# Four layers of shifted-window attention and MLP over image tokens

A Trainium2 kernel in raw Bass, and a series of changes to it. Each change is traced through the code, then its result is given.

The kernel holds each group of four images in SBUF as 128 window pairs, with room for a second group in `x`, and runs four layers over each of four groups, with 32 quads of four pairs per layer. The sync queue loads tokens and masks, the tensor engine does projections, scores, transposes and products, the scalar engine does exponentials, gelu and PSUM copies, and the vector and GpSimd engines do statistics, bias, softmax maxima and residuals. `quad_steps` runs each phase as a software pipeline in which different quads stand at different stages. PSUM is one tensor `ps` of eight banks, reused between attention and MLP. Explicit semaphores order the engines against each other: each stage's last instruction increments a counter, and the consumer waits for the counter value of its quad or pair.

## The inputs

The reference program's inputs, by name, type and shape:

~~~text
x: float32 [16, 56, 56, 96]
L0_conv_mask_matrix: float32 [1024, 1, 49, 49]
L0_conv_norm1_scale: float32 [96]
L0_conv_norm1_bias: float32 [96]
L0_conv_qkv_w: float32 [96, 288]
L0_conv_qkv_b: float32 [288]
L0_conv_rel_bias_table: float32 [169, 12]
L0_conv_proj_w: float32 [96, 96]
L0_conv_proj_b: float32 [96]
L0_conv_norm2_scale: float32 [96]
L0_conv_norm2_bias: float32 [96]
L0_conv_mlp_w1: float32 [96, 384]
L0_conv_mlp_b1: float32 [384]
L0_conv_mlp_w2: float32 [384, 96]
L0_conv_mlp_b2: float32 [96]
L1_conv_norm1_w: float32 [96]
L1_conv_norm1_b: float32 [96]
L1_conv_qkv_w: float32 [96, 288]
L1_conv_qkv_b: float32 [288]
L1_conv_rel_bias_table: float32 [169, 12]
L1_conv_proj_w: float32 [96, 96]
L1_conv_proj_b: float32 [96]
L1_conv_norm2_w: float32 [96]
L1_conv_norm2_b: float32 [96]
L1_conv_mlp_w1: float32 [96, 384]
L1_conv_mlp_b1: float32 [384]
L1_conv_mlp_w2: float32 [384, 96]
L1_conv_mlp_b2: float32 [96]
L2_conv_norm1_w: float32 [96]
L2_conv_norm1_b: float32 [96]
L2_conv_qkv_w: float32 [288, 96]
L2_conv_qkv_b: float32 [288]
L2_conv_rel_bias_table: float32 [169, 12]
L2_conv_proj_w: float32 [96, 96]
L2_conv_proj_b: float32 [96]
L2_conv_norm2_w: float32 [96]
L2_conv_norm2_b: float32 [96]
L2_conv_fc1_w: float32 [384, 96]
L2_conv_fc1_b: float32 [384]
L2_conv_fc2_w: float32 [96, 384]
L2_conv_fc2_b: float32 [96]
L3_conv_ln1_g: float32 [96]
L3_conv_ln1_b: float32 [96]
L3_conv_qkv_w: float32 [96, 288]
L3_conv_qkv_b: float32 [288]
L3_conv_proj_w: float32 [96, 96]
L3_conv_proj_b: float32 [96]
L3_conv_rpb_table: float32 [169, 4]
L3_conv_ln2_g: float32 [96]
L3_conv_ln2_b: float32 [96]
L3_conv_fc1_w: float32 [96, 384]
L3_conv_fc1_b: float32 [384]
L3_conv_ln3_g: float32 [384]
L3_conv_ln3_b: float32 [384]
L3_conv_fc2_w: float32 [384, 96]
L3_conv_fc2_b: float32 [96]
~~~

## The kernel

This version passes the check below. Parts that the changes do not touch are left out, as marked.

~~~python
import numpy as np
import concourse.bass as bass
from concourse import mybir
from contextlib import ExitStack
F32 = mybir.dt.float32
ALU = mybir.AluOpType
ACT = mybir.ActivationFunctionType
AX = mybir.AxisListType
B, H, W, C = 16, 56, 56, 96
WS, SHIFT = 7, 3
N = WS * WS
NWR = H // WS
PAIRS_IMG = NWR * NWR // 2
ROW2 = 64
TOK = ROW2 + WS * WS
PAIR = 2 * N
IMGS = 4
GROUPS = B // IMGS
NP = IMGS * PAIRS_IMG
QUAD = 4
NQ = NP // QUAD
HID = 4 * C
HC = HID // 128
LAYERS = 4
EPS = 1e-5
HEADS = [12, 12, 12, 4]
KEYROW = 4 * N
TABLE = 2 * WS - 1
P = 128
# ... lines 30 to 45 left out
    def __init__(self, index, count, offset=0, pairs=0, pair_count=None):
        self.base, self.count, self.offset = index, count, offset
        self.pairs, self.pair_count = pairs, pair_count
        self.static = isinstance(index, int)
    def __add__(self, d):
        return Unit(self.base, self.count, self.offset + d, self.pairs, self.pair_count)
    def __sub__(self, d):
        return self + -d
    def pair(self, d):
        return Unit(self.pairs, self.pair_count, self.offset * QUAD + d)
    @property
    def index(self):
        return self.base + self.offset
    @property
    def done(self):
        return self.count + self.offset + 1
def constants():
# ... lines 63 to 79 left out
    for v in range(4):
        m[0:N, v] = mask[2 * (v // 2)]
        m[ROW2:ROW2 + N, v] = mask[2 * (v // 2) + v % 2]
    c["mask4"] = m.reshape(P, 4 * N)
    return c
def build(nc, d, x_in, out):
    ctx = ExitStack()
    with ctx:
        def sb(name, shape):
            return ctx.enter_context(nc.sbuf_tensor(name, shape, F32))
        def sem(name):
            return ctx.enter_context(nc.semaphore(name))
        x = sb("x", [PAIR, 2 * NP, C])
        mask0 = sb("mask0", [TOK, 2, QUAD, N])
        mv = sb("mv", [PAIR, NP, 2])
        rstd = sb("rstd", [PAIR, NP])
        vpe = sb("vpe", [PAIR, NP])
        neghalf = sb("neghalf", [PAIR, QUAD])
        eps = sb("eps", [PAIR, QUAD])
        bst = sb("bst", [PAIR, 2, QUAD, 6])
        agg = sb("agg", [PAIR, 2, QUAD, 2])
        isum = sb("isum", [PAIR, IMGS])
        imean = sb("imean", [PAIR, IMGS])
        ident = sb("ident", [P, P])
        kmask = sb("kmask", [C, 2, 4])
        vmask = sb("vmask", [2 * N, 64])
        vones = sb("vones", [2 * N, 2])
        average = sb("average", [PAIR, PAIR])
        wqkv = sb("wqkv", [C + 1, LAYERS, 3 * C])
        wp = sb("wp", [C + 1, LAYERS, C])
        w1 = sb("w1", [C + 1, LAYERS, HID])
        w2 = sb("w2", [P, LAYERS, HC, C])
        c2 = sb("c2", [P, LAYERS, C])
        gb = sb("gb", [C, LAYERS, 4])
# ... lines 114 to 117 left out
        QT = sb("QT", [C, 2, QUAD, PAIR])
        room = sb("room", [P, 2 * QUAD * 2 * KEYROW])
        S = sb("S", [TOK, 2, 12 * N])
        mx = sb("mx", [TOK, 2, 12])
        PT = sb("PT", [PAIR, 2, 6, 2, N])
# ... lines 123 to 125 left out
        OT = sb("OT", [C + 1, QUAD, PAIR])
# ... lines 127 to 129 left out
        G = sb("G", [P, 2, HC, QUAD * PAIR])
# ... lines 131 to 134 left out
        gl = room[0:PAIR, 0:2 * QUAD * HID].rearrange("p (s j c) -> p s j c", s=2, j=QUAD)
        Vbd = Vroom[:, :].rearrange("p (s j w t n) -> p s j w t n", s=2, j=QUAD, w=2, t=6)
        Vbd3 = Vroom[:, 0:2 * QUAD * 2 * 100].rearrange("p (s j w t n) -> p s j w t n", s=2, j=QUAD, w=2, t=2)
        mask4 = G[:, 0, 0, 0:4 * N].rearrange("p (a b) -> p a b", a=4)
        ps = ctx.enter_context(nc.psum_tensor("ps", [P, 8, 512], F32))
        s_const = sem("const_loaded")
        s_braw = sem("bias_raw_loaded")
        s_braw0 = sem("first_bias_raw_loaded")
        s_bsec = sem("bias_raw_copied")
        s_tab = sem("bias_tables_ready")
        s_memset = sem("pads_set")
        s_x = sem("x_loaded")
        s_next = sem("next_group_loaded")
        s_out = sem("x_stored")
        s_fin = sem("group_finished")
        a_xn, a_t1, a_ht, a_v0, a_v0e, a_k, a_ke, a_q, a_qe, a_v2, a_v2e = (sem(n) for n in (
            "xn_ready", "xnT_done", "hT_ready", "v_first_done", "v_first_ready", "k_done", "k_ready",
            "q_done", "q_ready", "v_second_done", "v_second_ready"))
        a_mb, a_sc, a_bi, a_mx, a_sub, a_exp, a_pt, a_pte = (sem(n) for n in (
            "bias_masked", "scores_done", "biased", "max_ready", "sub_ready", "exp_ready", "PT_done", "PT_ready"))
        a_pv, a_rec, a_o, a_ot, a_ote, a_y, a_res = (sem(n) for n in (
            "pv_done", "recip_ready", "o_ready", "OT_done", "OT_ready", "y_done", "residual_done"))
        s_mask = [sem("mask_even_loaded"), sem("mask_odd_loaded")]
        s_ones = sem("output_pads_set")
        s_stand = sem("waits_held")
        (x_bn, x_agg, x_mv), (a_bn, a_agg, a_mv), (m_bn, m_agg, m_mv) = (
            [sem(f"{when}_{what}") for what in ("bn_stats_done", "bn_aggr_done", "mean_var_kept")]
            for when in ("load", "attention", "mlp"))
        s_chain = sem("norm_chain")
        s_nm = sem("norm_mean_ready")
        s_avg = sem("average_done")
        s_pow = sem("image_rstd_ready")
        s_ve = sem("token_var_eps_ready")
        s_rstd = sem("token_rstd_ready")
        m_xn, m_c2, m_t, m_h, m_w1, m_g, m_w2, m_res = (sem(n) for n in (
            "mlp_xn_ready", "mlp_bias_added", "mlp_xnT_done", "mlp_hT_ready", "mlp_w1_done",
            "mlp_gelu_ready", "mlp_w2_done", "mlp_residual_done"))
        l_w1, l_g, l_bn, l_mv, l_vp, l_pow, l_n, l_t, l_e = (sem(n) for n in (
            "ln3_w1_done", "ln3_gelu_ready", "ln3_bn_done", "ln3_mean_var", "ln3_var_eps", "ln3_rstd",
            "ln3_normed", "ln3_T_done", "ln3_T_ready"))
        block = ctx.enter_context(nc.Block())
        Sps = ps[0:TOK, 0:3, 0:KEYROW]
        PTps = ps[0:PAIR, 3:5, 0:3 * P].rearrange("p b (g q) -> p b g q", q=ROW2)
        O_BANK, Z_BANK, X_BANK = 5, 6, 7
        XTps = ps[0:C, X_BANK, 0:QUAD * PAIR]
        Vps = ps[0:PAIR, X_BANK, 0:4 * C]
        Kps = ps[0:C, Z_BANK, 0:QUAD * PAIR]
        OTps = ps[0:C, Z_BANK, 0:QUAD * P]
        Yps = ps[0:PAIR, Z_BANK, 0:QUAD * C]
        LAYER_WAITS = LAYERS * NP
        LAYER_QUADS = LAYERS * NQ
        RSTD_PHASES = 2 * LAYERS - 2
# ... lines 187 to 201 left out
        def outputs_of(nh):
            width = 2 * (C // nh) + 2
            return ps[0:TOK, O_BANK, 0:QUAD * width * nh // 2].rearrange("p (j b n) -> p j b n", j=QUAD, n=width)
        def stand(eng):
            eng.sem_inc(s_stand, 1)
        def waits(eng):
            def wait(s, p):
                if not (p.static and p.index < 0):
                    eng.wait_ge(s, p.done)
            return wait
        def runs():
            A = NWR
            for r in range(WS):
# ... lines 215 to 219 left out
                for a, row in rows:
                    for w in range(2):
                        for j in range(4):
# ... lines 223 to 226 left out
                            if w:
                                yield slice(q + cut, q + WS), a, j, row, (col + cut) % W
        def tokens(sp, g, store, s):
            dram = out if store else x_in
            rows_of = x[:, bass.ds((g % 2) * NP, NP), :].rearrange("p (a j) c -> p a j c", j=4)
            n = 0
            for q, a, j, row, col in runs():
                step = a.step or 1
                count = len(range(a.start, a.stop, step))
                far = bass.AP(dram.tensor, g * (IMGS * H * W * C) + (row * W + col) * C,
                              [[C, q.stop - q.start], [step * WS * W * C, count], [1, C]])
                near = rows_of[q, a, j, :]
                dst, src = (far, near) if store else (near, far)
                sp.dma_start(dst, src).then_inc(s, 16)
                n += 1
            return n
        def mask_quad(sp, g, q, slot):
            for w in range(2):
                src = bass.AP(d["L0_conv_mask_matrix"].tensor,
                              (g * NP + q * QUAD) * (2 * N * N) + w * N * N,
                              [[N, N], [2 * N * N, QUAD], [1, N]])
                sp.dma_start(mask0[ROW2 * w:ROW2 * w + N, slot, :, :], src).then_inc(s_mask[slot], 16)
        def mask_stream(sp, g):
            with sp.Fori(2, NQ, 2) as q:
                for j in range(2):
                    sp.wait_ge(a_mb, g * NP + q * QUAD + (j - 1) * QUAD)
                    mask_quad(sp, g, q + j, j)
        TOK_DMAS = len(list(runs()))
        LOADS = TOK_DMAS
        n_const = [0]
        def stage(l):
            return room[:, 12 * N * l:12 * N * l + HEADS[l] * N]
        def load_bias(eng, l, loaded):
            nh = HEADS[l]
            for r in range(WS):
                staged = stage(l)[WS * r:WS * (r + 1), :].rearrange("p (h a b) -> p h a b", h=nh, a=WS)
                for rk in range(WS):
                    src = bass.AP(d[names(l)["table"]].tensor, (r + rk) * TABLE,
                                  [[1, WS], [TABLE * TABLE, nh], [1, WS]])
                    eng.dma_start(staged[:, :, rk, :], src).then_inc(loaded, 16)
        @block.sync
        def _(sp):
            def load(dst, src):
                sp.dma_start(dst, src).then_inc(s_const, 16)
                n_const[0] += 16
            nc.disable_value_cache = True
# ... lines 273 to 277 left out
            for l in range(LAYERS):
                k = names(l)
                def row(name):
                    return d[k[name]].rearrange("(a n) -> a n", a=1)
                def col(name):
                    return d[k[name]].rearrange("(n a) -> n a", a=1)
                load(wqkv[0:C, l, :], d[k["wqkv"]])
# ... lines 285 to 302 left out
            with sp.Fori(1, GROUPS) as g:
                tokens(sp, g, False, s_x)
                sp.wait_ge(a_mb, g * NP)
                for q in range(2):
                    mask_quad(sp, g, q, q)
# ... lines 308 to 321 left out
        def _(pool):
# ... lines 323 to 335 left out
            for l in range(LAYERS):
                pool.dma_start(stage(l)[ROW2:ROW2 + N, :], stage(l)[0:N, :]).then_inc(s_bsec, 16)
            with pool.Fori(0, GROUPS) as g:
                xb = pool.snap((g % 2) * NP, min_val=0, max_val=NP)
                for l in range(LAYERS):
                    base = pool.snap(g * LAYER_QUADS + l * NQ)
                    mbase = base
                    def norm(k):
                        if l == 0:
                            pool.wait_ge(s_nm, g * 2 + k + 1)
                            pool.tensor_tensor(rstd[:, 0:IMGS], vpe[:, 0:IMGS], neghalf[:, 0:IMGS],
                                               ALU.pow).then_inc(s_pow, 1)
                    def token_rstd(first, phase):
                        count = (g * RSTD_PHASES + phase) * NQ
                        count = count + first.index // QUAD if first.static else pool.snap(count + first.index // QUAD)
                        four = bass.ds(first.index, QUAD)
                        pool.tensor_tensor(rstd[:, four], mv[:, four, 1], eps[:, :], ALU.add).then_inc(s_ve, 1)
                        pool.wait_ge(s_ve, count + 1)
                        stand(pool)
                        pool.tensor_tensor(rstd[:, four], rstd[:, four], neghalf[:, :], ALU.pow).then_inc(s_rstd, 1)
                    norm(0)
                    wait = waits(pool)
                    n = HEADS[l] * N
                    def masked(quad, j, s):
                        if s == 0:
                            loaded = (g * NQ + quad.index - j % 2 + 2) * 16
                            pool.wait_ge(s_mask[j % 2], loaded if quad.static else pool.snap(loaded))
                        masks_of = mask0[:, j % 2, s, :].unsqueeze(1).to_broadcast([TOK, 12, N])
                        pool.tensor_tensor(masked_bias[:, s % 2, :, :],
                                           bias[0][0:TOK, 0, :].rearrange("p (h k) -> p h k", k=N), masks_of,
                                           ALU.add).then_inc(a_mb, 1)
                    def attend(i, j, on):
                        for s in range(QUAD):
                            if l == 0 and s < 3 and on(0):
                                masked(i, j, s + 1)
                            if l == 0 and s == 3 and on(1):
                                masked(i + 1, j + 1, 0)
                            if on(0):
                                wait(a_mx, i.pair(s))
                                v = S[:, s % 2, 0:n].rearrange("p (h k) -> p h k", k=N)
                                m = mx[:, s % 2, 0:HEADS[l]].unsqueeze(2).to_broadcast([TOK, HEADS[l], N])
                                pool.tensor_tensor(v, v, m, ALU.subtract).then_inc(a_sub, 1)
                            if s == 0 and l > 0 and on(-3):
                                wait(a_mv, i - 3)
                                token_rstd(Unit((i - 3).index * QUAD, None), 2 * l - 1)
# ... lines 381 to 383 left out
                    def mlp(i, j0, on):
                        s = j0 % 2
                        if on(1):
                            p = i + 1
                            mwait(m_xn, p)
                            v = x[:, bass.ds(xb + p.index * QUAD, QUAD), :]
                            b = c2[0:PAIR, l, :].unsqueeze(1).to_broadcast([PAIR, QUAD, C])
                            pool.tensor_tensor(v, v, b, ALU.add).then_inc(m_c2, 1)
                        if l < LAYERS - 1 and on(-2):
                            mwait(m_mv, i - 2)
                            token_rstd(Unit((i - 2).index * QUAD, None), 2 * l)
                        if l == LAYERS - 1 and on(0):
                            pool.wait_ge(l_vp, g * NQ + i.index + 1)
                            pool.tensor_tensor(r3[:, s, :], vp3[:, s, :], neghalf[:, 0:QUAD],
                                               ALU.pow).then_inc(l_pow, 1)
                    quad_steps(pool, mbase, mlp)
        @block.scalar
        def _(act):
# ... lines 402 to 404 left out
            with act.Fori(0, GROUPS) as g:
                for l in range(LAYERS):
# ... lines 407 to 411 left out
                    def attend(i, j, on):
                        o = (j + 1) % 2
                        kind = 0 if nh == 12 else 1
                        def key_slot(a):
                            return act.activation(
                                Kbd[:, o, :, :, a, :].rearrange("p j w n -> p (j w) n"),
                                Kps.rearrange("p (g n) -> p g n", n=N), ACT.Copy, scale=kmask[:, kind, a:a + 1])
                        for s in range(QUAD):
                            e = (s + 1) % 2
                            prior = i.pair(s - 1)
                            has_prior = on(-1) if s == 0 else on(0)
                            if has_prior:
                                wait(a_sub, prior)
                                act.activation(S[:, e, 0:nh * N], S[:, e, 0:nh * N], ACT.Exp).then_inc(a_exp, 1)
                            if s == 1 and on(1):
                                wait(a_k, i + 1)
                                key_slot(0)
                                wait(a_q, i + 1)
                                act.activation(QT[:, o, :, :].rearrange("p j n -> p (j n)"), XTps, ACT.Copy,
                                               scale=float(C // nh) ** -0.5).then_inc(a_qe, 1)
                            if s == 2 and on(1):
                                key_slot(2)
                            if s == 3 and on(-1):
                                wait(a_ot, i - 1)
                                act.activation(OT[0:C, :, :].rearrange("p j (w n) -> p (j w) n", w=2),
                                               OTps.rearrange("p (g n) -> p g n", n=ROW2)[:, :, 0:N],
                                               ACT.Copy).then_inc(a_ote, 1)
                            if s == 3 and on(2):
                                wait(a_t1, i + 2)
                                act.activation(hT[0:C, :, :, :, :].rearrange("p j w a n -> p (j w) a n"),
                                               XTps.rearrange("p (g n) -> p g n", n=N).unsqueeze(2)
                                               .to_broadcast([C, 2 * QUAD, 2, N]), ACT.Identity, bias=gb[:, l, 1:2],
                                               scale=gb[:, l, 0:1]).then_inc(a_ht, 1)
                            if has_prior:
                                k = min(blocks, 3)
                                banks = blocks // k
                                wait(a_pt, prior)
                                act.activation(
                                    PT[:, e, 0:blocks, :, :].rearrange("p (b t) w n -> p b (t w) n", b=banks),
                                    PTps[:, 0:banks, 0:2 * k, 0:N], ACT.Copy).then_inc(a_pte, 1)
                            if s == 1 and on(1):
                                key_slot(1)
                            if s == 2 and on(1):
                                key_slot(3).then_inc(a_ke, 1)
# ... lines 456 to 458 left out
                    def mlp(i, j0, on):
                        s = j0 % 2
                        if on(1):
                            p, t = i + 1, (s + 1) % 2
                            mwait(m_t, p)
                            mwait(m_w1, p - 2)
                            act.activation(h4[0:C, t, :, :].rearrange("p a b -> p (a b)"),
                                           ps[0:C, t, 0:QUAD * PAIR], ACT.Identity,
                                           bias=gb[:, l, 3:4], scale=gb[:, l, 2:3]).then_inc(m_h, 1)
                        if on(0):
                            mwait(m_w1, i)
                            mwait(m_w2, i - 2)
                            func = ACT.Gelu_apprx_tanh if l == 0 else ACT.Gelu
                            act.activation(G[:, s, :, :], ps[:, 2:2 + HC, 0:QUAD * PAIR], func).then_inc(m_g, 1)
                    def mlp3(i, j0, on):
                        s = j0 % 2
# ... lines 475 to 489 left out
                        if on(2):
# ... lines 491 to 493 left out
                            act.activation(h4[0:C, s, :, :].rearrange("p a b -> p (a b)"),
                                           ps[0:C, 0, 0:QUAD * PAIR], ACT.Identity,
                                           bias=gb[:, l, 3:4], scale=gb[:, l, 2:3]).then_inc(m_h, 1)
                    quad_steps(act, mbase, mlp3 if l == LAYERS - 1 else mlp)
        @block.tensor
        def _(pe):
            pe.wait_ge(s_const, n_const[0])
            with pe.Fori(0, GROUPS) as g:
                for l in range(LAYERS):
                    base = pe.snap(g * LAYER_QUADS + l * NQ)
                    mbase = base
                    wait = waits(pe)
                    nh = HEADS[l]
                    blocks = nh // 2
                    Ops = outputs_of(nh)
                    def norm0(k):
                        for n in range(2):
                            pe.wait_ge(s_avg, g * 8 + 4 * k + 2 * n + 1)
                            pe.matmul(ps[0:PAIR, X_BANK, 0:IMGS], average[:, :], isum[:, :],
                                      start=True, stop=True).then_inc(s_avg, 1)
                    if l == 0:
                        norm0(0)
                    def attend(i, j, on):
                        t, o = j % 2, (j + 1) % 2
                        def project(dst, col, at):
                            return pe.matmul(dst.rearrange("p (g n) -> p g n", n=N), wqkv[:, l, col:col + C], at,
                                             start=True, stop=True)
                        def values(first):
                            for jj in range(2):
                                for w in range(2):
                                    twice = hT[:, first + jj, w, :, :].rearrange("p a n -> p (a n)")
                                    at = (2 * jj + w) * C
                                    last = pe.matmul(Vps[:, at:at + C], twice, wqkv[:, l, 2 * C:3 * C],
                                                     start=True, stop=True)
                            return last
                        tokens_of = hT[:, :, :, 0, :].rearrange("p j w n -> p (j w) n")
                        for s in range(QUAD):
                            e = (s + 1) % 2
                            prior, before = i.pair(s - 1), i.pair(s - 2)
                            if on(0):
                                if s == 0:
                                    wait(a_ke, i)
                                    wait(a_qe, i)
                                wait(a_bi, prior)
                                for k in range(3 if nh == 12 else 1):
                                    rows = slice(32 * k, 32 * (k + 1)) if nh == 12 else slice(0, C)
                                    for w in range(2):
                                        q = QT[rows, t, s, 0:ROW2] if w == 0 else QT[rows, t, s, N:PAIR]
                                        out = Sps[0:ROW2, k, :] if w == 0 else Sps[ROW2:TOK, k, :]
                                        last = pe.matmul(out, q, Kbd[rows, t, s, w, :, :].rearrange("p a n -> p (a n)"),
                                                         start=True, stop=True)
                                last.then_inc(a_sc, 1)
                            if s == 0 and on(-2):
                                wait(a_ote, i - 2)
                                for p in range(QUAD):
                                    last = pe.matmul(Yps[:, C * p:C * (p + 1)], OT[:, p, :], wp[:, l, :],
                                                     start=True, stop=True)
                                last.then_inc(a_y, 1)
                            if s == 0 and on(1):
                                wait(a_ht, i + 1)
                                values(0).then_inc(a_v0, 1)
                            if s == 1 and on(1):
                                wait(a_res, i - 2)
                                project(Kps, C, tokens_of).then_inc(a_k, 1)
                                wait(a_v0e, i + 1)
                                project(XTps, 0, tokens_of).then_inc(a_q, 1)
                            if s == 2 and on(1):
                                wait(a_qe, i + 1)
                                values(2).then_inc(a_v2, 1)
                            if s == 3 and on(-1):
                                wait(a_o, i - 1)
                                if on(1):
                                    wait(a_ke, i + 1)
                                for p in range(QUAD):
                                    last = pe.transpose(OTps[:, P * p:P * p + TOK], Ot[:, p, :], ident[0:TOK, 0:TOK])
                                last.then_inc(a_ot, 1)
                            if s == 3 and on(2):
                                wait(a_xn, i + 2)
                                if on(1):
                                    wait(a_v2e, i + 1)
                                for p in range(QUAD):
                                    last = pe.transpose(XTps[:, PAIR * p:PAIR * (p + 1)], xn[:, p, :],
                                                        ident[0:PAIR, 0:PAIR])
                                last.then_inc(a_t1, 1)
                            if on(-1) if s == 0 else on(0):
                                wait(a_exp, prior)
                                wait(a_pte, before)
                                for b in range(blocks):
                                    at = PTps[:, b // 3, 2 * (b % 3):2 * (b % 3) + 2, :]
                                    last = pe.transpose(at.rearrange("p w q -> p (w q)")[:, 0:TOK],
                                                        S[:, e, PAIR * b:PAIR * (b + 1)], ident[0:TOK, 0:TOK])
                                last.then_inc(a_pt, 1)
                            if on(-1) if s < 2 else on(0):
                                wait(a_pte, before)
                                p = (s + 2) % 4
                                if s == 2:
                                    wait(a_o, i - 1)
                                    wait(a_v0e, i)
                                if s == 0:
                                    wait(a_v2e, i - 1)
                                room_of = Vbd if nh == 12 else Vbd3
                                for b in range(blocks):
                                    for w in range(2):
                                        last = pe.matmul(Ops[ROW2 * w:ROW2 * w + N, p, b, :], PT[:, s % 2, b, w, :],
                                                         room_of[:, o if s < 2 else t, p, w, b, :],
                                                         start=True, stop=True)
                                if s == 1:
                                    last.then_inc(a_pv, 1)
                    quad_steps(pe, base, attend, 4)
                    if l == 0:
                        norm0(1)
                    mwait = waits(pe)
                    lbase = g * NQ
                    def second(p, t):
                        mwait(m_g, p)
                        mwait(m_res, p - 2)
                        for j in range(QUAD):
                            for c in range(HC):
                                last = pe.matmul(ps[0:PAIR, 6 + t, C * j:C * (j + 1)],
                                                 G[:, t, c, PAIR * j:PAIR * (j + 1)], w2[:, l, c, :],
                                                 start=(c == 0), stop=(c == HC - 1))
                        last.then_inc(m_w2, 1)
                    def first(p, t, bank):
                        mwait(m_xn, p)
                        for j in range(QUAD):
                            last = pe.transpose(ps[0:C, bank, PAIR * j:PAIR * (j + 1)], xn4[:, t, j, :], ident[0:PAIR, 0:PAIR])
                        last.then_inc(m_t, 1)
                    def mlp(i, j0, on):
                        s = j0 % 2
                        o = (s + 1) % 2
                        if on(1):
                            mwait(m_h, i - 1)
                            first(i + 1, o, o)
                        if on(0):
                            mwait(m_h, i)
                            mwait(m_g, i - 1)
                            for c in range(HC):
                                last = pe.matmul(
                                    ps[:, 2 + c, 0:QUAD * PAIR], w1[:, l, P * c:P * (c + 1)],
                                    h4[:, s, :, :].rearrange("p a q -> p (a q)"),
                                    start=True, stop=True)
                            last.then_inc(m_w1, 1)
                        if on(-1):
                            second(i - 1, o)
                    def mlp3(i, j0, on):
                        s = j0 % 2
                        o = (s + 1) % 2
                        if on(1):
                            p = i + 1
                            mwait(m_h, p)
                            for j in range(QUAD):
                                k = (lbase + p.index) * QUAD + j
                                if not (p.static and p.index * QUAD + j < 2):
                                    pe.wait_ge(l_g, k - 1)
                                last = pe.matmul(ps[0:PAIR, 1 + j % 2, 0:HID], h4[:, o, j, :], w1[:, l, :],
                                                 start=True, stop=True).then_inc(l_w1, 1)
                            pe.wait_ge(l_w1, (lbase + p.index + 1) * QUAD)
                            pe.sem_inc(m_w1, 1)
                        if on(0):
                            pe.wait_ge(l_n, lbase + i.index + 1)
                            mwait(m_g, i - 1)
                            for j in range(QUAD):
# ... lines 656 to 666 left out
        def _(dve):
# ... lines 668 to 686 left out
            dve.wait_ge(s_tab, LAYERS)
            def stats(u, half, at, n, t, bn):
                stand(dve)
                for j in range(n):
                    last = dve.bn_stats(bst[:, t, j, :], x[:, half + (at + j), :])
                last.then_inc(bn, 1)
            def aggregate(u, n, t, bn, ag):
                dve.wait_ge(bn, u.done)
                stand(dve)
                for j in range(n):
                    last = dve.bn_aggr(agg[:, t, j, :], bst[:, t, j, :])
                last.then_inc(ag, 1)
            def keep(u, at, n, t, ag, kept):
                dve.wait_ge(ag, u.done)
                dve.tensor_copy(mv[:, bass.ds(at, n), :], agg[:, t, 0:n, :]).then_inc(kept, 1)
            def all_stats(u, half, at, n, t, bn, ag, kept):
                stats(u, half, at, n, t, bn)
                aggregate(u, n, t, bn, ag)
                keep(u, at, n, t, ag, kept)
            dve.wait_ge(s_x, 16 * LOADS)
            def load_stats(i, j, on):
                if on(0):
                    stats(i, 0, i.index * QUAD, QUAD, j % 2, x_bn)
                if on(-1):
                    aggregate(i - 1, QUAD, (j + 1) % 2, x_bn, x_agg)
                    keep(i - 1, (i - 1).index * QUAD, QUAD, (j + 1) % 2, x_agg, x_mv)
            quad_steps(dve, 0, load_stats, 2)
            with dve.Fori(0, GROUPS) as g:
                xb = dve.snap((g % 2) * NP, min_val=0, max_val=NP)
                next_xb = dve.snap(((g + 1) % 2) * NP, min_val=0, max_val=NP)
                for l in range(LAYERS):
# ... lines 718 to 725 left out
                    def norm(k):
                        if l > 0:
                            dve.wait_ge(s_rstd, (g * RSTD_PHASES + 2 * l - 1 + k) * NQ)
                            stand(dve)
                            return
                        if k:
                            dve.wait_ge(a_mv, base + NQ)
                        else:
                            dve.wait_ge(x_mv, (g + 1) * NQ)
                        done = g * 2 + k
                        chain = g * 8 + 4 * k
# ... lines 737 to 741 left out
                        dve.wait_ge(s_avg, chain + 2)
                        dve.tensor_copy(imean[:, :], ps[0:PAIR, X_BANK, 0:IMGS]).then_inc(s_chain, 1)
                        dve.wait_ge(s_chain, ch + 1)
                        dve.tensor_tensor(dev, means, imb, ALU.subtract).then_inc(s_chain, 1)
# ... lines 746 to 751 left out
                        dve.wait_ge(s_avg, chain + 4)
                        dve.tensor_scalar(vpe[:, 0:IMGS], ps[0:PAIR, X_BANK, 0:IMGS], EPS, None, ALU.add).then_inc(s_nm, 1)
                        dve.tensor_copy(means, imb).then_inc(s_chain, 1)
                        dve.wait_ge(s_pow, done + 1)
# ... lines 756 to 759 left out
                    scale = vpe if l == 0 else rstd
                    def normed(dst, p):
                        return dve.tensor_scalar(dst, x[:, xb + p, :], mv[:, p, 0:1], scale[:, bass.ds(p, 1)],
                                                 ALU.subtract, ALU.mult)
                    norm(0)
                    Ops = outputs_of(nh)
                    if l in (0, 3):
                        ones = Vbd if nh == 12 else Vbd3
                        dve.tensor_copy(ones[:, :, :, :, :, 2 * dh:2 * dh + 2].rearrange("p s j w t n -> p (s j w t) n"),
                                        vones[:, :].unsqueeze(1).to_broadcast([PAIR, 16 * blocks, 2]))
                    dve.memset(ps[:, O_BANK, :], 1.0).then_inc(s_ones, 1)
                    dve.wait_ge(s_ones, g * LAYERS + l + 1)
                    vb, vm = (Vbd, vmask[:, 0:16]) if nh == 12 else (Vbd3, vmask[:, 16:64])
                    def attend(i, j, on):
                        t, o = j % 2, (j + 1) % 2
                        def values(first):
                            return dve.tensor_tensor(
                                vb[:, o, first:first + 2, :, :, 0:2 * dh].rearrange("p j w t n -> p (j w t) n"),
                                Vps.rearrange("p (t n) -> p t n", n=2 * dh),
                                vm.unsqueeze(1).to_broadcast([PAIR, 4 * blocks, 2 * dh]), ALU.mult)
# ... lines 780 to 783 left out
                        for s in range(QUAD):
                            e = s % 2
                            if s == 2 and on(-1):
                                wait(a_pv, i - 1)
                                dve.reciprocal(rec[:, 0:QUAD * nh].rearrange("p (t a) -> p t a", a=2),
                                               Ops[:, :, :, 2 * dh:2 * dh + 2].rearrange("p j t a -> p (j t) a")
                                               ).then_inc(a_rec, 1)
                                wait(a_rec, i - 1)
                                dve.tensor_tensor(
                                    Ot[:, :, :].rearrange("p j (t a n) -> p (j t) a n", t=blocks, a=2),
                                    Ops[:, :, :, 0:2 * dh].rearrange("p j t (a n) -> p (j t) a n", a=2),
                                    rec[:, 0:QUAD * nh].rearrange("p (t a) -> p t a", a=2).unsqueeze(3)
                                    .to_broadcast([TOK, QUAD * blocks, 2, dh]), ALU.mult).then_inc(a_o, 1)
                            if on(0):
                                u = i.pair(s)
                                if l == 0:
                                    b = masked_bias[:, e, :, :].rearrange("p h k -> p (h k)")
                                    dve.wait_ge(a_mb, g * NP + u.index + 1)
                                    if not i.static:
                                        stand(dve)
# ... lines 804 to 809 left out
                                wait(a_sc, u)
                                dve.tensor_tensor(dst, scores, b, ALU.add).then_inc(a_bi, 1)
                                wait(a_bi, u)
                                dve.reduce_max(mx[:, e, 0:nh], S[:, e, 0:n].rearrange("p (h k) -> p h k", k=N),
# ... lines 814 to 819 left out
                            if s == 0 and on(1):
                                wait(a_v0, i + 1)
                                values(0).then_inc(a_v0e, 1)
                            if s == 1 and on(2):
                                if on(1):
# ... lines 825 to 828 left out
                            if s == 2 and on(1):
                                wait(a_v2, i + 1)
                                values(2).then_inc(a_v2e, 1)
                            if s == 3 and on(-2):
                                wait(a_res, i - 2)
# ... lines 834 to 843 left out
                    def mlp(i, j0, on):
                        s = j0 % 2
                        o = (s + 1) % 2
                        if last_layer and on(0):
                            dve.wait_ge(l_pow, lbase + i.index + 1)
                            for j in range(QUAD):
                                last = dve.tensor_scalar(gl[:, s, j, :], gl[:, s, j, :], mv3[:, s, j, 0:1],
                                                         r3[:, s, j:j + 1], ALU.subtract, ALU.mult)
                            last.then_inc(l_n, 1)
                        if on(2):
                            p = i + 2
                            mwait(m_t, p - 2)
                            for j in range(QUAD):
                                last = normed(xn4[:, s, j, :], p.index * QUAD + j)
                            last.then_inc(m_xn, 1)
                        if last_layer and on(1):
                            p = i + 1
                            for j in range(QUAD):
                                dve.wait_ge(l_g, (lbase + p.index) * QUAD + j + 1)
                                last = dve.bn_stats(bst[:, o, j, :], gl[:, o, j, :])
                            last.then_inc(l_bn, 1)
                            dve.wait_ge(l_bn, lbase + p.index + 1)
                            stand(dve)
                            for j in range(QUAD):
                                last = dve.bn_aggr(mv3[:, o, j, :], bst[:, o, j, :])
                            last.then_inc(l_mv, 1)
                            dve.wait_ge(l_mv, lbase + p.index + 1)
                            dve.tensor_scalar(vp3[:, o, :], mv3[:, o, :, 1], EPS, None, ALU.add).then_inc(l_vp, 1)
                        if last_layer and on(0):
                            u = Unit(0, next_count, i.index) if i.static else Unit(
                                i.base, dve.snap(next_count + i.base), i.offset)
                            all_stats(u, next_xb, i.index * QUAD, QUAD, s, x_bn, x_agg, x_mv)
                        if on(-1):
                            p = i - 1
                            mwait(m_w2, p)
                            mwait(m_c2, p)
                            v = x[:, bass.ds(xb + p.index * QUAD, QUAD), :]
                            dve.tensor_tensor(v, ps[0:PAIR, 6 + o, 0:QUAD * C].rearrange("p (a c) -> p a c", c=C), v,
                                              ALU.add).then_inc(m_res, 1)
                            if not last_layer:
                                mwait(m_res, p)
                                all_stats(p, xb, p.index * QUAD, QUAD, o, m_bn, m_agg, m_mv)
                    quad_steps(dve, mbase, mlp)
                dve.wait_ge(m_res, (g + 1) * (LAYERS * NQ))
                for s in (m_bn, m_agg, m_mv):
                    dve.sem_inc(s, NQ)
                dve.sem_inc(s_fin, 1)
_CONST = constants()
def kernel(**inputs):
# ... lines 893 to 896 left out
    def give(name, a):
        a = np.ascontiguousarray(a)
        arrays[name + "_dram"] = a
        d[name] = nc.dram_tensor(name + "_dram", a.shape, mybir.dt.from_np(a.dtype), kind="ExternalInput").ap()
# ... lines 901 to 910 left out
    out = nc.dram_tensor("out_0_dram", (B, H, W, C), F32, kind="ExternalOutput").ap()
# ... lines 912 to 915 left out
~~~

## The check

Each version is built for the chip and then run in the instruction-level simulator with its race detector on. The run must end, and the outputs must be finite and agree with the reference within bounds. A version can fail by a data race (a PSUM bank conflict among them), a semaphore race, a deadlock, NaN or inf, wrong values, a read of memory that it has not written, or a refusal by the build. The simulator fills memory that was never written with NaN and refuses most reads of bytes that still belong to an earlier tile.

## Change 1, to the kernel above

~~~diff
--- before.py
+++ after.py
@@ -506,8 +506,12 @@
                     nh = HEADS[l]
                     blocks = nh // 2
                     Ops = outputs_of(nh)
+                    def busy(bank, times):
+                        for _ in range(times):
+                            pe.matmul(ps[:, bank, :], ident[:, :], w2[:, :, :, :].rearrange("p l c n -> p (l c n)")[:, 0:512], start=True, stop=True)
                     def norm0(k):
                         for n in range(2):
+                            busy(0, 4)
                             pe.wait_ge(s_avg, g * 8 + 4 * k + 2 * n + 1)
                             pe.matmul(ps[0:PAIR, X_BANK, 0:IMGS], average[:, :], isum[:, :],
                                       start=True, stop=True).then_inc(s_avg, 1)
@@ -576,8 +580,9 @@
                                                         ident[0:PAIR, 0:PAIR])
                                 last.then_inc(a_t1, 1)
                             if on(-1) if s == 0 else on(0):
+                                wait(a_pte, before)
+                                pe.transpose(ps[:, 3, 0:P], ident[:, :], ident[:, :])
                                 wait(a_exp, prior)
-                                wait(a_pte, before)
                                 for b in range(blocks):
                                     at = PTps[:, b // 3, 2 * (b % 3):2 * (b % 3) + 2, :]
                                     last = pe.transpose(at.rearrange("p w q -> p (w q)")[:, 0:TOK],
@@ -621,6 +626,8 @@
                     def mlp(i, j0, on):
                         s = j0 % 2
                         o = (s + 1) % 2
+                        if i.static and i.index < 0:
+                            busy(5, 3)
                         if on(1):
                             mwait(m_h, i - 1)
                             first(i + 1, o, o)
~~~

The change adds scratch matmuls through a new `busy` helper on bank 0 in `norm0` and bank 5 in early `mlp` steps, and a scratch transpose into bank 3 ahead of `wait(a_exp, prior)`. Two things are to be checked: whether every reader of bank 3 is finished when the scratch transpose issues, and whether `O_BANK` holds nothing still needed when `busy(5, 3)` writes it.

`PTps` is banks 3 and 4, and the scalar engine's copy into `PT` ends in `.then_inc(a_pte, 1)`. At the scratch transpose, `before` is the newest pair transposed; `prior` follows later in the same step. With `wait(a_pte, before)` passed, bank 3 has no reader. The wait is skipped only for pair -1, in step 0 at `s` = 1. By then the tensor engine has passed `wait(a_ke, i)`, raised by an activation behind all MLP activations in the scalar engine's strict FIFO queue. The vector engine's `mlp` reads only banks 6 and 7.

`O_BANK` is 5. The last read of `Ops`, the `Ot` product, carries `a_o`, and `wait(a_o, i - 1)` for quad 31 precedes the MLP. `mlp` uses banks 0 to 4, 6 and 7, and the next layer's `dve.memset` refills bank 5 after `mwait(m_w2, p)`, which matmuls behind `busy` raise.

Bank 0 in `norm0` is closed too: `mwait(m_h, p)` covers the MLP reads of layer 3, and `wait(a_exp, prior)` for pair 127 follows that pair's score read. All scratch products are finite and overwritten before use.

Verdict: it passes the check.

Result: the version passed the check.

## Change 2, to the kernel above

~~~diff
--- before.py
+++ after.py
@@ -154,7 +154,7 @@
             "bias_masked", "scores_done", "biased", "max_ready", "sub_ready", "exp_ready", "PT_done", "PT_ready"))
         a_pv, a_rec, a_o, a_ot, a_ote, a_y, a_res = (sem(n) for n in (
             "pv_done", "recip_ready", "o_ready", "OT_done", "OT_ready", "y_done", "residual_done"))
-        s_mask = [sem("mask_even_loaded"), sem("mask_odd_loaded")]
+        s_mask = sem("mask_loaded")
         s_ones = sem("output_pads_set")
         s_stand = sem("waits_held")
         (x_bn, x_agg, x_mv), (a_bn, a_agg, a_mv), (m_bn, m_agg, m_mv) = (
@@ -245,7 +245,7 @@
                 src = bass.AP(d["L0_conv_mask_matrix"].tensor,
                               (g * NP + q * QUAD) * (2 * N * N) + w * N * N,
                               [[N, N], [2 * N * N, QUAD], [1, N]])
-                sp.dma_start(mask0[ROW2 * w:ROW2 * w + N, slot, :, :], src).then_inc(s_mask[slot], 16)
+                sp.dma_start(mask0[ROW2 * w:ROW2 * w + N, slot, :, :], src).then_inc(s_mask, 16)
         def mask_stream(sp, g):
             with sp.Fori(2, NQ, 2) as q:
                 for j in range(2):
@@ -358,8 +358,9 @@
                     n = HEADS[l] * N
                     def masked(quad, j, s):
                         if s == 0:
-                            loaded = (g * NQ + quad.index - j % 2 + 2) * 16
-                            pool.wait_ge(s_mask[j % 2], loaded if quad.static else pool.snap(loaded))
+                            loaded = (g * NQ) * 32 + (quad.index + 1) * 32 if quad.static else pool.snap(
+                                (g * NQ) * 32 + (quad.index + 1) * 32)
+                            pool.wait_ge(s_mask, loaded)
                         masks_of = mask0[:, j % 2, s, :].unsqueeze(1).to_broadcast([TOK, 12, N])
                         pool.tensor_tensor(masked_bias[:, s % 2, :, :],
                                            bias[0][0:TOK, 0, :].rearrange("p (h k) -> p h k", k=N), masks_of,
~~~

The change replaces the two per-slot semaphores in `s_mask` with one, and `masked` waits for a total of 32 per quad. Two things are to be checked: whether reaching `loaded` on `s_mask` proves that both DMAs of that quad have landed while the other slot's may be in flight, and whether the new total matches the DMAs issued by `mask_quad` across groups.

`mask_quad` issues two DMAs per quad, `w` = 0 and 1, each with `.then_inc(s_mask, 16)`. `mask_stream` starts at quad 2, so quads 0 and 1 are issued ahead of it, as in `for q in range(2):`, with no wait between them. Four DMAs are then in flight on one counter that can climb to 64. For quad 0 of group 0, `loaded` is 0 + (0 + 1) * 32 = 32.

The Trainium skill's page "DMA: Bandwidth & Descriptors" states that a DMA's 16 comes from engines finishing independently, and that completion is not FIFO per issuing engine. The two DMAs into slot 1 can therefore supply some or all of the 32 while slot 0 is still landing. `pool.wait_ge(s_mask, loaded)` does not prove that `mask0[:, 0, 0, :]` is present.

The total itself agrees: 32 quads of two DMAs give 1024 per group, which is `(g * NQ) * 32` at the next group's start. The arithmetic is right, but the first wait can be met by either quad's DMAs, so `masked` may add stale mask rows on a chip as well.

Verdict: it fails with a semaphore race.

Result: the version failed with a semaphore race.

~~~text
SemaphoreRace: Pool (I-10514) waits for semaphore $136 mask_loaded >= 32, which can be met by SP (I-341) (incremented it to 16), SP (I-342) (incremented it to 32) and also by SP (I-343) (incremented it to 48), SP (I-344) (incremented it to 64): on hardware the wait may pass after either.
~~~

## Change 3, to the kernel above

~~~diff
--- before.py
+++ after.py
@@ -543,6 +543,22 @@
                                         last = pe.matmul(out, q, Kbd[rows, t, s, w, :, :].rearrange("p a n -> p (a n)"),
                                                          start=True, stop=True)
                                 last.then_inc(a_sc, 1)
+                            if on(-1) if s < 2 else on(0):
+                                wait(a_pte, before)
+                                p = (s + 2) % 4
+                                if s == 2:
+                                    wait(a_o, i - 1)
+                                    wait(a_v0e, i)
+                                if s == 0:
+                                    wait(a_v2e, i - 1)
+                                room_of = Vbd if nh == 12 else Vbd3
+                                for b in range(blocks):
+                                    for w in range(2):
+                                        last = pe.matmul(Ops[ROW2 * w:ROW2 * w + N, p, b, :], PT[:, s % 2, b, w, :],
+                                                         room_of[:, o if s < 2 else t, p, w, b, :],
+                                                         start=True, stop=True)
+                                if s == 1:
+                                    last.then_inc(a_pv, 1)
                             if s == 0 and on(-2):
                                 wait(a_ote, i - 2)
                                 for p in range(QUAD):
@@ -576,8 +592,8 @@
                                                         ident[0:PAIR, 0:PAIR])
                                 last.then_inc(a_t1, 1)
                             if on(-1) if s == 0 else on(0):
+                                wait(a_pte, before)
                                 wait(a_exp, prior)
-                                wait(a_pte, before)
                                 for b in range(blocks):
                                     at = PTps[:, b // 3, 2 * (b % 3):2 * (b % 3) + 2, :]
                                     last = pe.transpose(at.rearrange("p w q -> p (w q)")[:, 0:TOK],
~~~

The change adds a copy of the `Ops` matmul block right after the scores, leaves the later block in place, and swaps the `a_pte` and `a_exp` waits before the `PTps` transposes. Two things are to be checked: whether `a_pv` advances at the rate that `wait(a_pv, i - 1)` counts, and whether no matmul writes `Ops` while the vector engine reads it for `rec` and `Ot`.

In step `i` = 1 at `s` = 1 the new block writes `p` = 3 of quad 0, and its last matmul does `last.then_inc(a_pv, 1)`. The old block further down the same step writes the same slice and increments again. `a_pv` therefore gains two per quad, while `wait(a_pv, i - 1)` counts one: for quad 0 of the first layer it asks for 1, and the first increment gives it.

The vector engine then runs `dve.reciprocal` on `Ops`, bank 5, in its step 1 at `s` = 2. The tensor engine still has the two projections, six transposes and twelve more matmuls into `Ops` to issue, and no vector wait covers these matmuls. Bank 5 can thus be written and read at once on the same partitions. The Trainium skill's page "PSUM — Partial Sum Buffer" says the hardware does not arbitrate this and raises a collision.

The count drifts further: quad 1's threshold of 2 is already reached by quad 0's second increment, but quad 0's overlap comes first. The swapped waits are harmless, since the scalar engine raises `a_pte` for `before` ahead of `a_exp` for `prior`.

Verdict: it fails with a data race.

Result: the version failed with a data race.

~~~text
PsumBankConflict: PSUM bank conflict (core 0): DVE READ(ps) and the earlier PE WRITE(ps) both use PSUM bank 5, partitions 0-31, and nothing orders them: the earlier instruction is PE instruction #197 and engine DVE is only synchronized with PE instructions through #182. Two engines may not access one 2048-byte PSUM bank within the same 32-partition quadrant at the same time, reads included and whether or not their bytes overlap (here partitions 0-48 on PE and 0-112 on DVE): the bank is one single-ported RAM per partition and the hardware does not arbitrate. On trn2 the NEFF runs to completion and NRT reports TRAINIUM_NC_ERROR_TYPE_PSUM_COLLISION (NRT_EXEC_COMPLETED_WITH_ERR, code 1004), a colliding read can return corrupted data and a colliding Activation or DVE write is mostly dropped; measured for every pairing of a PE write, an Activation read or write and a DVE read or write in one block, clean across quadrants and across banks. Order the two with a semaphore wait, or put them on different banks. (neuron-cc's scheduler fences such pairs, in a pass concourse does not run; Tile serializes the accesses to each PSUM bank.)
[cut]
~~~

## Change 4, on top of change 1

~~~diff
--- before.py
+++ after.py
@@ -534,6 +534,10 @@
                         for s in range(QUAD):
                             e = (s + 1) % 2
                             prior, before = i.pair(s - 1), i.pair(s - 2)
+                            if i.static and i.index < 0:
+                                busy(0, 2 if s in (0, 3) else 1)
+                            if i.static and i.index == 0 and s < 2:
+                                busy(3, 2)
                             if on(0):
                                 if s == 0:
                                     wait(a_ke, i)
@@ -580,9 +584,8 @@
                                                         ident[0:PAIR, 0:PAIR])
                                 last.then_inc(a_t1, 1)
                             if on(-1) if s == 0 else on(0):
+                                wait(a_exp, prior)
                                 wait(a_pte, before)
-                                pe.transpose(ps[:, 3, 0:P], ident[:, :], ident[:, :])
-                                wait(a_exp, prior)
                                 for b in range(blocks):
                                     at = PTps[:, b // 3, 2 * (b % 3):2 * (b % 3) + 2, :]
                                     last = pe.transpose(at.rearrange("p w q -> p (w q)")[:, 0:TOK],
@@ -626,8 +629,6 @@
                     def mlp(i, j0, on):
                         s = j0 % 2
                         o = (s + 1) % 2
-                        if i.static and i.index < 0:
-                            busy(5, 3)
                         if on(1):
                             mwait(m_h, i - 1)
                             first(i + 1, o, o)
~~~

The change adds `busy` matmuls on banks 0 and 3 in early `attend` steps, and removes the scratch transpose before the `PTps` transposes and `busy(5, 3)` in `mlp`. Two things are to be checked: whether the preceding MLP's reads of banks 0 and 3 are finished before `busy` writes them, and whether `busy(3, 2)` issues only while `PTps` holds no transpose awaiting its copy to `PT`.

Bank 0 in the MLP holds transposes that the scalar engine reads into `h4`, ending in `m_h`. The tensor engine passes `mwait(m_h, i)` in `mlp`, or `mwait(m_h, p)` in `mlp3`, for each of 32 quads before the next layer. At `i.index < 0` no scores exist yet, so bank 0 has no reader. Bank 3 is read by gelu in layers 0 to 2, and `second` waits with `mwait(m_g, p)` for every quad. After layer 3, step -1 has already passed `wait(a_ht, i + 1)` and `wait(a_qe, i + 1)`, raised by activations behind that MLP in the scalar engine's strict FIFO queue.

`busy(3, 2)` stands at the top of step 0 for `s` = 0 and 1. Transposes into `PTps` need `on(-1)` at `s` = 0, false there; the first, for pair 0, is issued at `s` = 1 after `busy`. The previous attention's pair 127 was covered by `wait(a_pte, before)` in step 32. No copy to `PT` is outstanding.

Removing the scratch transpose leaves both waits ahead of the real transposes, which rewrite every column the copy reads.

Verdict: it passes the check.

Result: the version passed the check.

## Change 5, on top of change 4

~~~diff
--- before.py
+++ after.py
@@ -584,8 +584,9 @@
                                                         ident[0:PAIR, 0:PAIR])
                                 last.then_inc(a_t1, 1)
                             if on(-1) if s == 0 else on(0):
+                                wait(a_pte, before)
+                                pe.transpose(ps[:, 3, 0:P], ident[:, :], ident[:, :])
                                 wait(a_exp, prior)
-                                wait(a_pte, before)
                                 for b in range(blocks):
                                     at = PTps[:, b // 3, 2 * (b % 3):2 * (b % 3) + 2, :]
                                     last = pe.transpose(at.rearrange("p w q -> p (w q)")[:, 0:TOK],
@@ -629,6 +630,8 @@
                     def mlp(i, j0, on):
                         s = j0 % 2
                         o = (s + 1) % 2
+                        if i.static and i.index < 0:
+                            busy(5, 3)
                         if on(1):
                             mwait(m_h, i - 1)
                             first(i + 1, o, o)
~~~

The change puts a scratch transpose into bank 3 between `wait(a_pte, before)` and `wait(a_exp, prior)`, and adds `busy(5, 3)` in early `mlp` steps. Two things are to be checked: whether the bank 3 readers are finished at each scratch transpose, including where `before` is negative and its wait is skipped, and whether `busy(5, 3)` is ordered against the vector engine's reads and memset of `O_BANK`.

The scratch transpose writes 128 columns of bank 3. In attention the copy from `PTps` into `PT` reads that bank and raises `a_pte`. Pair `before` is the last one transposed, so `wait(a_pte, before)` leaves nothing unread, and the transposes of `prior` come after the scratch write on the same engine. At the scratch transpose `before` is negative once per layer, in step 0 at `s` = 1. There `wait(a_ke, i)` and `wait(a_qe, i)` at `s` = 0 have passed; both counters come from activations queued behind the preceding MLP's activations in a strict FIFO queue, and the vector engine's `mlp` reads only banks 6 and 7. `busy(3, 2)` in that step is the tensor engine's own earlier write.

In bank 5, `reciprocal` is followed by `wait(a_rec, i - 1)` and the `Ot` product, which raises `a_o`. The tensor engine passes `wait(a_o, i - 1)` for quad 31 in step 32, ahead of `mlp`. On the other side, the vector engine passes `mwait(m_w2, p)` for every quad before the next layer's `dve.memset(ps[:, O_BANK, :], 1.0)`. `m_w2` comes from matmuls issued after `busy(5, 3)`, and matmuls complete in program order, so reads and memset are both ordered.

Verdict: it passes the check.

Result: the version passed the check.

## Change 6, on top of change 4

~~~diff
--- before.py
+++ after.py
@@ -629,6 +629,8 @@
                     def mlp(i, j0, on):
                         s = j0 % 2
                         o = (s + 1) % 2
+                        if i.static and i.index < 0:
+                            busy(5, 3)
                         if on(1):
                             mwait(m_h, i - 1)
                             first(i + 1, o, o)
~~~

The change adds three scratch matmuls into bank 5, through `busy(5, 3)`, at the `mlp` steps whose index is static and negative. Two things are to be checked: whether the vector engine's last reads of `Ops` are finished when these matmuls issue, and whether the `O_BANK` memset of the next layer is ordered after them and restores the ones before that layer reads `Ops`.

The vector engine reads `Ops` twice per quad: `dve.reciprocal`, then, behind `wait(a_rec, i - 1)`, the product into `Ot` with `.then_inc(a_o, 1)`. The tensor engine reaches `wait(a_o, i - 1)` at `s` = 3 for each quad, the last being quad 31 in step 32. That precedes every `mlp` step in its program, so no read of bank 5 is left when `busy(5, 3)` issues. Apart from `busy(5, 3)`, the printed `mlp` functions use banks 0 to 4, 6 and 7 and do not touch bank 5.

The next layer's `dve.memset(ps[:, O_BANK, :], 1.0)` follows the vector engine's `mwait(m_w2, p)` for quad 31. `second` raises `m_w2` on its final matmul, issued after the scratch ones. The Trainium skill's page "TensorE: Matmul & The Clock Gate" states that matmuls start and complete in program order, so the scratch writes are finished.

The memset covers all 128 partitions and 512 columns. `dve.wait_ge(s_ones, g * LAYERS + l + 1)` stands before `attend`, and the first product into `Ops` waits for `a_v0e`, raised after it. Rows 49 to 63, which no product writes, hold 1.0 again when `Ops` is read.

Verdict: it passes the check.

Result: the version passed the check.
